# A change to a kernel

A Trainium2 kernel in raw Bass. Each change is traced through the code before it is run; then its result is given, and at the end why.

## The inputs

From the reference program:

~~~python
kernel_name = 'mk_conv_attn_hybrid_d2_conv_nhwc512_r4_12e8d4'
~~~

The reference program's inputs, by name, type and shape:

~~~text
x: float32 [8, 16, 16, 128]
L0_conv_Wf: float32 [128, 16]
L0_conv_bf: float32 [16]
L0_conv_Wg: float32 [128, 16]
L0_conv_bg: float32 [16]
L0_conv_Wh: float32 [128, 16]
L0_conv_bh: float32 [16]
L0_conv_Wv: float32 [16, 128]
L0_conv_bv: float32 [128]
L0_conv_gamma: float32 []
L1_attn_v: float32 [128, 1]
L1_attn_W1: float32 [128, 128]
L1_attn_W2: float32 [128, 128]
L1_attn_W3: float32 [128, 128]
L1_ffn_Wr: float32 [8, 128]
L1_ffn_br: float32 [8]
L1_ffn_W1: float32 [8, 128, 256]
L1_ffn_b1: float32 [8, 256]
L1_ffn_W2: float32 [8, 256, 128]
L1_ffn_b2: float32 [8, 128]
~~~

## The kernel

This version passes the check below. Parts that the changes do not touch are left out, as marked.

~~~python
from contextlib import ExitStack
import numpy as np
import concourse.bass as bass
from concourse import mybir
F32 = mybir.dt.float32
BF16 = mybir.dt.bfloat16
F16 = mybir.dt.float16
I32 = mybir.dt.int32
U32 = mybir.dt.uint32
ALU = mybir.AluOpType
ACT = mybir.ActivationFunctionType
AX_X = mybir.AxisListType.X
P = 128
B = 8
S = 256
D = 128
DH = 16
WIN = 5
OLD = WIN - 1
HALF = S // P
TS = 16
TILES = S // TS
E = 8
HID = 256
# ... lines 25 to 36 stand in the diff
    a = np.exp(np.log(1e-8) + NODE_H * np.arange(NODES)).astype(np.float32)
    h = np.float32(NODE_H)
    return a, h, float(np.sum(float(h) * np.tanh(a.astype(np.float64))))
def shape_constants():
# ... lines 41 to 52 stand in the diff
    x_tok_dram = x.rearrange("b h w c -> b (h w) c").rearrange("b (u p) c -> p (b u) c", p=P)
    out_dram = out.rearrange("b h w c -> b (h w) c")
    with ExitStack() as ctx:
        def sb(name, shape, dt=F32):
            return ctx.enter_context(nc.sbuf_tensor(name, shape, dt))
        def pair(name, shape, dt=F32):
            return [sb(f"{name}{i}", shape, dt) for i in range(2)]
        def sem(name):
            return ctx.enter_context(nc.semaphore(name))
        bank = [ctx.enter_context(nc.psum_tensor(f"bank{i}", [P, 512], F32)) for i in range(8)]
        cst = sb("cst", [P, 2 * P + 1 + E + W4])
        ident = cst[:, 0:P]
        fold_w = cst[:, P:2 * P]
        half_nodes = cst[0:NODES, 2 * P:2 * P + 1]
        iota8 = cst[:, 2 * P + 1:2 * P + 1 + E]
        g_init = cst[:, 2 * P + 1 + E:]
        w1 = sb("w1", [P, D])
        w2 = sb("w2", [P, D])
        w3 = sb("w3", [P, D])
        w13 = sb("w13", [P, D])
# ... lines 73 to 84 stand in the diff
        bhc = sb("bhc", [DH, 1])
        gam = sb("gam", [DH, 1])
        wv = sb("wv", [DH, P])
        bvc = sb("bvc", [P, 1])
        wr_rows = sb("wr_rows", [E, D])
        wrT = sb("wrT", [P, E])
        brb = sb("brb", [P, E])
        f1 = sb("f1", [P, E, HID])
        f2 = sb("f2", [P, UNITS, D])
        b1_rows = sb("b1_rows", [UNITS, P])
        b1T = sb("b1T", [P, UNITS])
        b2s = sb("b2s", [E, D])
        neghalf = sb("neghalf", [P, HALF])
        x_tok = sb("x_tok", [P, B * HALF, D])
        xT = sb("xT", [P, B, S])
# ... lines 100 to 116 left out
        hp = [sb(f"hp{i}", [P, S + WIN, B], F16) for i in range(2)]
        hst = pair("hst", [P, STG])
        hpst = [pair(f"hpst{i}_", [P, STG], F16) for i in range(2)]
        Tf = pair("Tf", [P, W5])
        Tp = [pair(f"Tp{i}_", [P, W5], F16) for i in range(2)]
        th = pair("th", [P, W5, 2])
        GF = pair("GF", [P, W4])
        Z = pair("Z", [NODES, W4])
        DE = pair("DE", [P, W5, 2])
        CC = pair("CC", [P, W5 + B, 2])
        Rp = [pair(f"Rp{i}_", [P, B], F16) for i in range(2)]
        yh = sb("yh", [P, B])
        ybuf = pair("ybuf", [P, TS, B])
        t2T = sb("t2T", [P, B, TS])
        acc = pair("acc", [P, D])
        mst = sb("mst", [P, 6])
        mmv = sb("mmv", [P, 2])
        mve = sb("mve", [P, 1])
        mrs = sb("mrs", [P, 1])
        xn = sb("xn", [P, D])
        xnT = [pair(f"xnT{i}_", [P, P], F16) for i in range(2)]
        lg = sb("lg", [P, E])
        top = sb("top", [P, 8])
        topi = sb("topi", [P, 8], U32)
        topf = sb("topf", [P, 8])
        mask0 = sb("mask0", [P, E])
        mask = sb("mask", [P, E])
# ... lines 144 to 153 stand in the diff
        psA = bank[0:2]
        psS = bank[2:4]
        psH = bank[4]
        psO = bank[5:7]
        psT = bank[7]
        ld_cst, ld_x, ld_w, ld_attn, ld_ffn = (sem(n) for n in ("ld_cst", "ld_x", "ld_w", "ld_attn", "ld_ffn"))
        prep = sem("prep")
        pads, init = sem("pads"), sem("init")
        xt_ps, xt_sb, xt_sb_act, fg_ps, fg_sb, hh_ps, hh_sb = (sem(n) for n in ("xt_ps", "xt_sb", "xt_sb_act", "fg_ps", "fg_sb", "hh_ps", "hh_sb"))
        wt_ps, wt_sb = sem("wt_ps"), sem("wt_sb")
        sc_ps, mx_done, exp_done, rs_done, pn_done = (sem(n) for n in ("sc_ps", "mx_done", "exp_done", "rs_done", "pn_done"))
        pt_ps, pt_sb, cx_ps, cx_sb, o_ps, t1_done = (sem(n) for n in ("pt_ps", "pt_sb", "cx_ps", "cx_sb", "o_ps", "t1_done"))
        tk_ps, bst_done, bmv_done, bve_done, brs_done, bnm_done = (
            sem(n) for n in ("tk_ps", "bst_done", "bmv_done", "bve_done", "brs_done", "bnm_done"))
        hn_done, ht_ps, ht_done = sem("hn_done"), sem("ht_ps"), sem("ht_done")
# ... lines 169 to 171 left out
        split, fsplit = sem("split"), sem("fsplit")
        projected = sem("projected")
        t1_ready = sem("t1_ready")
        tf_ready = sem("tf_ready")
        t2_ready = sem("t2_ready")
        score_ready = sem("score_ready")
# ... lines 178 to 181 left out
        r2_ready = sem("r2_ready")
        g_ready = sem("g_ready")
        f_ready = sem("f_ready")
        y_ready = sem("y_ready")
        yh_ready = sem("yh_ready")
        c_ready = sem("c_ready")
        d_ready = sem("d_ready")
        e_ready = sem("e_ready")
        t2_done, tok_ps, copied, stats, aggr, ve_done, rstd_done, xn_done, xn_ps, xnT_done, xnT2_done, lg_ps = (
            sem(n) for n in ("t2_done", "tok_ps", "copied", "stats", "aggr", "ve_done", "rstd_done", "xn_done",
                             "xn_ps", "xnT_done", "xnT2_done", "lg_ps"))
        lg_done, top_done, topi_done, topf_done, m0_done, mask_done, dl_done, ul_done, rl_done, r2_done, el_done = (
            sem(n) for n in ("lg_done", "top_done", "topi_done", "topf_done", "m0_done", "mask_done", "dl_done",
                             "ul_done", "rl_done", "r2_done", "el_done"))
        es_done, ers_done, comb_done, ct_ps, ct_done, b2_ps, b2_done = (
            sem(n) for n in ("es_done", "ers_done", "comb_done", "ct_ps", "ct_done", "b2_ps", "b2_done"))
# ... lines 198 to 204 stand in the diff
        def in5(ap):
            return ap.rearrange("p (w b) -> p w b", b=B)
        def over_tiles(eng, tile):
            for k in range(2):
                tile(k, TS * k, TS, True)
            with eng.Fori(0, (TILES - 2) // 2) as p:
                base = p * (2 * TS)
# ... lines 212 to 218 stand in the diff
            has, has2 = j >= 0 and not last, j2 >= 0
            unit = expert = None
            if i >= LEAD and has:
                unit = (j % 2, jb, i - LEAD)
            if i < LEAD and has2:
                unit = (j2 % 2, jb2, i - LEAD + UNITS)
            if i >= ACC_LAG and (i - ACC_LAG) % 2 == 0 and has:
                expert = (j % 2, jb, (i - ACC_LAG) // 2)
            if i < ACC_LAG and (i - ACC_LAG) % 2 == 0 and has2 and (i + TS - ACC_LAG) // 2 < E:
                expert = (j2 % 2, jb2, (i + TS - ACC_LAG) // 2)
            return ((j % 2, jb) if has else None), unit, expert
        @block.sync
        def _(sp):
            sp.dma_start(cst[:, :], consts).then_inc(ld_cst, 16)
            sp.dma_start(x_tok[:, :, :], x_tok_dram).then_inc(ld_x, 16)
            for dst, src in ((w1[:, :], W1), (w2[:, :], W2), (w3[:, :], W3), (vcol[:, :], v)):
                sp.dma_start(dst, src).then_inc(ld_w, 16)
            sp.dma_start(f1[:, :, :], F1.rearrange("e d h -> d e h")).then_inc(ld_ffn, 16)
# ... lines 237 to 240 left out
            staged = [(hT, hst, hst_loaded)] + [(hp[i], hpst[i], hpst_loaded[i]) for i in range(2)]
            for k in range(2):
                for src, dst, done in staged:
                    if k:
                        sp.wait_ge(done, 16)
                    sp.dma_start(dst[k][:, :], src[:, TS * k:TS * k + TS + WIN, :].rearrange("p t b -> p (t b)")
                                 ).then_inc(done, 16)
            def load(m, base):
                at = (base + TS) * B
                sp.wait_ge(th_ready, base + 1)
                for src, dst, done in staged:
                    flat = src[:, :, :].rearrange("p t b -> p (t b)")
                    sp.dma_start(dst[(m + 1) % 2][:, :], flat[:, bass.ds(at, STG)]).then_inc(done, 16)
            def store(j, base):
                end = base + TS
                sp.wait_ge(acc_done, end)
                sp.wait_ge(b2_done, end)
                sp.dma_start(out_dram[:, bass.ds(base, TS), :], acc[j % 2][:, :]).then_inc(stored, 16)
            load(1, TS)
            with sp.Fori(0, (TILES - 4) // 2) as p:
                base = p * (2 * TS)
                for m in (2, 3):
                    load(m, base + m * TS)
                    store(m - 2, base + (m - 2) * TS)
            load(TILES - 2, (TILES - 2) * TS)
            for j in range(TILES - 4, TILES):
                store(j, j * TS)
            sp.wait_ge(stored, (TILES + 1) * TS)
        @block.gpsimd
        def _(pool):
            for t in [hT] + hp:
                pool.memset(t[:, S:S + WIN, :], 0.0).then_inc(pads, 1)
            pool.memset(neghalf[:, :], -0.5).then_inc(pads, 1)
            pool.memset(acc[1][:, :], 0.0).then_inc(stored, TS)
            pool.wait_ge(pads, 4)
# ... lines 276 to 289 stand in the diff
                    jb = early[1]
                    pool.wait_ge(ve_done, jb + TS)
                    pool.tensor_tensor(mrs[:, :], mve[:, :], neghalf[:, 0:1], ALU.pow).then_inc(rstd_done, TS)
            over_tiles(pool, tile)
        @block.scalar
        def _(act):
            act.dma_start(wfg[:, 0:DH], Wf).then_inc(ld_attn, 16)
            act.dma_start(wfg[:, 32:32 + DH], Wg).then_inc(ld_attn, 16)
            act.dma_start(wh[:, :], Wh).then_inc(ld_attn, 16)
            act.dma_start(wv[:, :], Wv).then_inc(ld_attn, 16)
            act.dma_start(bfg[0:DH, :], bf.rearrange("(p o) -> p o", o=1)).then_inc(ld_attn, 16)
            act.dma_start(bfg[32:32 + DH, :], bg.rearrange("(p o) -> p o", o=1)).then_inc(ld_attn, 16)
            act.dma_start(bhc[:, :], bh.rearrange("(p o) -> p o", o=1)).then_inc(ld_attn, 16)
            act.dma_start(bvc[:, :], bv.rearrange("(p o) -> p o", o=1)).then_inc(ld_attn, 16)
            act.dma_start(gam[:, :], gamma.partition_broadcast(DH)).then_inc(ld_attn, 16)
            act.dma_start(brb[:, :], br.partition_broadcast(P)).then_inc(ld_ffn, 16)
# ... lines 306 to 308 left out
            for g in (1, 3):
                act.wait_ge(xt_ps, g + 1)
                act.copy(xT[:, 2 * g:2 * g + 2, :].rearrange("p b s -> p (b s)"), bank[g % 2][:, :]).then_inc(xt_sb_act, 1)
            act.wait_ge(hh_ps, 1)
            act.copy(hh[:, :, :].rearrange("p i d -> p (i d)"), bank[4][:, 0:B * HALF * DH]).then_inc(hh_sb, 1)
            def exp_rows(b):
# ... lines 315 to 317 left out
                for u in range(HALF):
                    act.activation(prob[b % 2][:, u, :], bank[b % 2][:, u * S:(u + 1) * S], ACT.Exp,
                                   bias=nmax[b % 2][:, u:u + 1], accum_out=esum[b % 2][:, u:u + 1]).then_inc(exp_done, 1)
            def copy_probT(b):
# ... lines 322 to 324 left out
                act.copy(probT[b % 2][:, :, :].rearrange("p j n -> p (j n)"), bank[2 + b % 2][:, :]).then_inc(pt_sb, 1)
            def normalise(b):
# ... lines 327 to 329 left out
                    act.wait_ge(ht_ps, b - 1)
                for u in range(HALF):
                    act.activation(hn[b % 2][:, u, :], bank[6][:, u * P:(u + 1) * P], ACT.Identity,
                                   bias=bnm[b % 2][:, u:u + 1], scale=brs[b % 2][:, u:u + 1]).then_inc(hn_done, 1)
            def copy_hT(b):
                act.wait_ge(ht_ps, b + 1)
                act.copy(hp[0][:, 0:S, b], bank[7][:, 0:S]).then_inc(h1_done, 1)
                act.copy(hT[:, 0:S, b], bank[7][:, 0:S]).then_inc(ht_done, 1)
            for i in range(B + 3):
                if i < B:
                    exp_rows(i)
                if 0 <= i - 1 < B:
                    copy_probT(i - 1)
                if 0 <= i - 2 < B:
                    normalise(i - 2)
# ... lines 345 to 352 stand in the diff
            tanh_of_item(1)
            act.wait_ge(z_ready, 1)
            act.activation(GF[1][0:NODES, :], Z[1][:, :], ACT.Tanh, bias=half_nodes, scale=half_nodes).then_inc(f_ready, 1)
            def tile(k, base, steps, chain):
                for i in range(steps):
                    first = k == 0 and i == 0
                    n = base + i
                    p = (i - 1) % 2
                    early, unit, _ = experts_step(k, base, i, k > TILES)
# ... lines 362 to 383 stand in the diff
            over_tiles(act, tile)
        @block.tensor
        def _(pe):
            pe.wait_ge(ld_cst, 16)
            pe.wait_ge(ld_x, 16)
            for g in range(4):
                if g >= 2:
                    pe.wait_ge((xt_sb, xt_sb_act)[g % 2], 1)
                for c in range(4):
                    mm = pe.transpose(bank[g % 2][:, c * P:(c + 1) * P], x_tok[:, 4 * g + c, :], ident)
                mm.then_inc(xt_ps, 1)
            pe.wait_ge(xt_sb, 2)
            pe.wait_ge(xt_sb_act, 2)
            pe.wait_ge(ld_attn, 16 * 9)
# ... lines 398 to 408 left out
            pe.transpose(bank[5][:, 0:E], wr_rows[:, :], ident[0:E, 0:E])
# ... lines 410 to 455 left out
                for u in range(HALF):
                    mm = pe.transpose(bank[7][:, u * P:(u + 1) * P], hn[b % 2][:, u, :], ident)
                mm.then_inc(ht_ps, 1)
            for i in range(B + 3):
                if i < B:
                    scores(i)
                if 0 <= i - 1 < B:
                    transpose_prob(i - 1)
                    context(i - 1)
                    project_out(i - 1)
                    transpose_t1(i - 1)
                if 0 <= i - 2 < B:
                    transpose_h(i - 2)
            for done in hpst_loaded:
# ... lines 470 to 494 stand in the diff
                    pe.transpose(psT[:, 0:P], t2T[:, :, :].rearrange("p b t -> p (b t)"), ident).then_inc(tok_ps, TS)
# ... lines 496 to 504 stand in the diff
                    mm.then_inc(lg_ps, TS)
# ... lines 506 to 512 stand in the diff
                for i in range(steps):
                    first = k == 0 and i == 0
# ... lines 515 to 537 stand in the diff
                        jp, jb, u = before
                        e, half = u // HH, u % HH
                        pe.wait_ge(gelu_done, jb + u + 1)
                        if half == 0 and not (k == 1 and e < 2):
                            pe.wait_ge(acc_done, jb + 2 * (e - 2) + 2)
                        mm = pe.matmul(psO[e % 2][:, 0:D], hid[u % 2][:, :], f2[:, u, :],
                                       start=(half == 0), stop=(half == HH - 1))
                        if half == HH - 1:
                            mm.then_inc(down_ps, 2)
                    if unit:
# ... lines 548 to 571 stand in the diff
            dve.tensor_tensor(w13[:, :], w1[:, :], w3[:, :], ALU.add).then_inc(prep, 1)
# ... lines 573 to 582 stand in the diff
            dve.tensor_copy(xT[:, 4:6, :].rearrange("p b s -> p (b s)"), bank[0][:, :]).then_inc(xt_sb, 1)
            dve.wait_ge(ld_attn, 16 * 9)
            for c in range(4):
                dve.wait_ge(fg_ps, c + 1)
                for dst, q in ((fT, 0), (gT, 32)):
                    dve.tensor_scalar(dst[:, 2 * c:2 * c + 2, :].rearrange("p b s -> p (b s)"),
                                      bank[2 + c % 2][q:q + DH, :], bfg[q:q + DH, 0:1], None, ALU.add
                                      ).then_inc(fg_sb, 1)
            dve.wait_ge(wt_ps, 1)
# ... lines 592 to 598 stand in the diff
                    dve.wait_ge(exp_done, 2 * (b - 1))
                dve.tensor_reduce(nmax[b % 2][:, :], bank[b % 2][:, :].rearrange("p (u m) -> p u m", u=HALF),
                                  AX_X, ALU.max, negate=True).then_inc(mx_done, 1)
            def normalise_prob(b):
                dve.wait_ge(exp_done, 2 * (b + 1))
                dve.reciprocal(rsum[b % 2][:, :], esum[b % 2][:, :]).then_inc(rs_done, 1)
                dve.wait_ge(rs_done, b + 1)
                for u in range(HALF):
                    ins = dve.tensor_scalar(prob[b % 2][:, u, :], prob[b % 2][:, u, :], rsum[b % 2][:, u:u + 1], None,
                                            ALU.mult)
                ins.then_inc(pn_done, 1)
            def context(b):
                dve.wait_ge(cx_ps, b + 1)
                if b >= 2:
                    dve.wait_ge(o_ps, b - 1)
                dve.tensor_scalar(ctxT[b % 2][:, :], bank[4][0:DH, 0:S], bhc[:, 0:1], gam[:, 0:1], ALU.add, ALU.mult
                                  ).then_inc(cx_sb, 1)
            def residual(b):
                dve.wait_ge(o_ps, b + 1)
                dve.scalar_tensor_tensor(t1T[:, :, b], bank[5][:, 0:S], bvc[:, 0:1], xT[:, b, :], ALU.add, ALU.add
                                         ).then_inc(t1_done, 1)
            def moments(b):
# ... lines 621 to 632 left out
                dve.tensor_scalar(bve[b % 2][:, :], bmv[b % 2][:, :, 1], EPS, None, ALU.add).then_inc(bve_done, 1)
# ... lines 634 to 636 left out
                dve.scalar_tensor_tensor(bnm[b % 2][:, :], bmv[b % 2][:, :, 0], -1.0, brs[b % 2][:, :], ALU.mult,
                                         ALU.mult).then_inc(bnm_done, 1)
            def second_part_h(b):
# ... lines 640 to 642 left out
                dve.tensor_tensor(hp[1][:, 0:S, b], bank[7][:, 0:S], hp[0][:, 0:S, b], ALU.subtract).then_inc(h2_done, 1)
# ... lines 644 to 653 left out
            for q in range(2):
                dve.memset(th[q][:, :, 0], 0.0).then_inc(init, 1)
                dve.memset(th[q][:, W4:W5, 1], 1.0).then_inc(init, 1)
                dve.memset(CC[q][:, :, :], 0.0).then_inc(init, 1)
                dve.memset(GF[q][NODES:P, :], 0.0).then_inc(init, 1)
                dve.memset(Z[q][:, :], 1.0).then_inc(z_ready if q == 1 else init, 1)
            dve.memset(Rp[0][0][:, :], 0.0).then_inc(r1_ready, 1)
            dve.memset(Rp[1][0][:, :], 0.0).then_inc(r2_ready, 1)
            dve.wait_ge(init, 9)
            dve.tensor_copy(GF[1][NODES:P, :], g_init[NODES:P, :]).then_inc(g_ready, 1)
            dve.wait_ge(tf_ready, 1)
            dve.wait_ge(t1_ready, 1)
            dve.tensor_tensor(Tp[1][1][:, :], Tf[1][:, :], Tp[0][1][:, :], ALU.subtract).then_inc(t2_ready, 1)
            dve.wait_ge(hst_loaded, 16)
            dve.tensor_copy(ybuf[0][:, 0, :], hst[0][:, 0:B]).then_inc(y_ready, 1)
            for side, ready in ((0, d_ready), (1, e_ready)):
                dve.tensor_scalar(DE[0][:, :, side].rearrange("p (w b) -> p w b", b=B), bc(hst[0][:, 0:B]), 0.5, None,
                                  ALU.mult).then_inc(ready, 1)
            def early_work(i, par, jb):
                n = jb + TS
                if i == 0:
                    dve.wait_ge(y_ready, n)
                    t1 = t1T[:, :, :].rearrange("p t b -> p (t b)")[:, bass.ds(jb * B, TS * B)]
                    dve.tensor_tensor(t2T[:, :, :].rearrange("p b t -> p t b"), in5(t1), ybuf[par][:, :, :], ALU.add
                                      ).then_inc(t2_done, TS)
# ... lines 679 to 687 stand in the diff
                    dve.wait_ge(aggr, n)
                    dve.tensor_scalar(mve[:, :], mmv[:, 1:2], EPS, None, ALU.add).then_inc(ve_done, TS)
                if i == 3:
                    dve.wait_ge(rstd_done, n)
# ... lines 692 to 726 stand in the diff
                    dve.reciprocal(ers[:, :], es[:, :]).then_inc(ers_done, TS)
                    dve.wait_ge(ers_done, n)
                    dve.wait_ge(mask_done, n)
                    dve.scalar_tensor_tensor(comb[par][:, :], el[:, :], ers[:, 0:1], mask[:, :], ALU.mult, ALU.mult
                                             ).then_inc(comb_done, TS)
# ... lines 732 to 744 stand in the diff
                    dve.wait_ge(comb_done, jb + TS)
# ... lines 746 to 752 stand in the diff
            def tile(k, base, steps, chain):
                for i in range(steps):
                    n = base + i
                    p, q = (i - 1) % 2, i % 2
                    early, _, expert = experts_step(k, base, i, k > TILES)
                    if chain and not (k == 0 and i == 0):
# ... lines 759 to 764 stand in the diff
                        mix(p, 0, B).then_inc(crit_ready, 1)
                        dve.scalar_tensor_tensor(Z[p][:, 0:W4 - B], th[p][0:NODES, B:W4, 1], -1.0,
                                                 th[p][0:NODES, B:W4, 1], ALU.mult, ALU.max).then_inc(z_ready, 1)
# ... lines 768 to 774 stand in the diff
                                                 ).then_inc(r2_ready, 1)
                        if i == 0:
                            dve.wait_ge(hst_loaded, base + TS)
                        y = ybuf[k % 2][:, i, :]
                        dve.scalar_tensor_tensor(y, attended, 0.0, hst[k % 2][:, i * B:(i + 1) * B], ALU.max, ALU.add
                                                 ).then_inc(y_ready, 1)
                        mix(p, B, W5).then_inc(c_ready, 1)
                        dve.wait_ge(y_ready, n + 1)
# ... lines 783 to 796 stand in the diff
        "L1_ffn_br", "L1_ffn_W1", "L1_ffn_b1", "L1_ffn_W2", "L1_ffn_b2"]
def kernel(**inputs):
    import numpy as _np
    import concourse.bacc as _bacc
    from concourse import mybir as _mybir
    from concourse.bass_utils import run_bass_kernel_spmd as _run
    nc = _bacc.Bacc("TRN2", target_bir_lowering=False, num_devices=1)
    arrays, args = {}, []
    for name in _INS:
        a = _np.ascontiguousarray(inputs[name])
        arrays[f"in_{name}_dram"] = a
        args.append(nc.dram_tensor(f"in_{name}_dram", a.shape, _mybir.dt.from_np(a.dtype), kind="ExternalInput").ap())
    c = shape_constants()
    arrays["shape_constants_dram"] = c
# ... lines 811 to 815 left out
~~~

## The check

Each version is built for the chip and then run in the instruction-level simulator with its race detector on. The run must end, and the outputs must be finite and agree with the reference within bounds. A version can fail by a data race, a semaphore race, a deadlock, NaN or inf, wrong values, a read of memory that it has not written, or a refusal by the build. The simulator fills memory that was never written with NaN and refuses most reads of bytes that still belong to an earlier tile.

## Change 1, to the kernel above

~~~diff
--- before.py
+++ after.py
@@ -25,12 +25,14 @@
 HH = HID // P
 UNITS = E * HH
 LEAD = 5
-ACC_LAG = 9
+ACC_LAG = 10
 W5 = WIN * B
 W4 = OLD * B
 HCOLS = (S + WIN) * B
 STG = (TS + WIN) * B
+B2_STEP = 13
 EPS = 1e-5
+WS = 64.0
 NODES = 64
 NODE_H = (np.log(22.0) - np.log(1e-8)) / (NODES - 1)
 def node_constants():
@@ -41,12 +43,12 @@
     a, h, _ = node_constants()
     c = np.zeros((P, 2 * P + 1 + E + W4), np.float32)
     c[:, 0:P] = np.eye(P)
-    c[0:NODES, P:2 * P] = h
+    c[0:NODES, P:2 * P] = h * np.float32(WS)
     c[NODES, P:2 * P] = 1.0
     c[0:NODES, 2 * P] = a / 2
     c[:, 2 * P + 1:2 * P + 1 + E] = np.arange(E)
     for j in range(OLD):
-        c[:, 2 * P + 1 + E + j * B:2 * P + 1 + E + (j + 1) * B] = -np.log(OLD - j)
+        c[:, 2 * P + 1 + E + j * B:2 * P + 1 + E + (j + 1) * B] = -np.log(OLD - j) * WS
     return c
 def build(nc, x, Wf, bf, Wg, bg, Wh, bh, Wv, bv, gamma, v, W1, W2, W3, Wr, br, F1, b1, F2, b2, consts, out):
     K0 = node_constants()[2]
@@ -73,12 +75,10 @@
         vcol = sb("vcol", [P, 1])
         vrep = sb("vrep", [P, P])
         def parts(name, n):
-            return [sb(f"{name}_{i}", [P, n], BF16) for i in range(3)]
+            return [sb(f"{name}_{i}", [P, n], F16) for i in range(2)]
         w2p, w3p, w13p, vp, nvp, wrp = (parts(n, P if n != "wrp" else E) for n in ("w2p", "w3p", "w13p", "vp", "nvp", "wrp"))
         f1p = parts("f1p", E * HID)
-        rest = sb("rest", [P, P])
-        rest_r = sb("rest_r", [P, E])
-        rest_f = sb("rest_f", [P, E * HID])
+        f1s = sb("f1s", [P, E * HID])
         wfg = sb("wfg", [P, 48])
         wh = sb("wh", [P, DH])
         bfg = sb("bfg", [48, 1])
@@ -144,10 +144,10 @@
         dl = sb("dl", [P, E])
         ul = sb("ul", [P, E])
         rl = sb("rl", [P, E])
-        r2 = sb("r2", [P, E])
         el = sb("el", [P, E])
         es = sb("es", [P, 1])
         ers = sb("ers", [P, 1])
+        r2 = sb("r2", [P, E])
         comb = pair("comb", [P, E])
         combT = sb("combT", [E, P])
         hid = pair("hid", [P, P])
@@ -198,7 +198,7 @@
         up_ps, gelu_done = sem("up_ps"), sem("gelu_done")
         down_ps, acc_done = sem("down_ps"), sem("acc_done")
         stored = sem("stored")
-        SPLITS = 4 * 4 + 3 + 4
+        SPLITS = 4 * 2 + 2 + 2
         block = ctx.enter_context(nc.Block())
         def bc(ap, n=WIN):
             return ap.unsqueeze(1).to_broadcast([P, n, B])
@@ -212,7 +212,7 @@
                 tile(2, base + 2 * TS, TS, True)
                 tile(3, base + 3 * TS, TS, True)
             tile(TILES, TS * TILES, TS, False)
-            tile(TILES + 1, TS * (TILES + 1), LEAD + ACC_LAG, False)
+            tile(TILES + 1, TS * (TILES + 1), ACC_LAG, False)
         def experts_step(k, base, i, last):
             j, jb = k - 1, base - TS
             j2, jb2 = k - 2, base - 2 * TS
@@ -276,14 +276,11 @@
             for b in range(B):
                 pool.wait_ge(bve_done, b + 1)
                 pool.tensor_tensor(brs[b % 2][:, :], bve[b % 2][:, :], neghalf[:, :], ALU.pow).then_inc(brs_done, 1)
-            whole = f1[:, :, :].rearrange("p e h -> p (e h)")
-            pool.tensor_copy(f1p[0][:, :], whole).then_inc(fsplit, 1)
+            pool.tensor_scalar(f1s[:, :], f1[:, :, :].rearrange("p e h -> p (e h)"), WS, None, ALU.mult).then_inc(fsplit, 1)
             pool.wait_ge(fsplit, 1)
-            pool.tensor_tensor(rest_f[:, :], whole, f1p[0][:, :], ALU.subtract).then_inc(fsplit, 1)
+            pool.tensor_copy(f1p[0][:, :], f1s[:, :]).then_inc(fsplit, 1)
             pool.wait_ge(fsplit, 2)
-            pool.tensor_copy(f1p[1][:, :], rest_f[:, :]).then_inc(fsplit, 1)
-            pool.wait_ge(fsplit, 3)
-            pool.tensor_tensor(f1p[2][:, :], rest_f[:, :], f1p[1][:, :], ALU.subtract).then_inc(fsplit, 1)
+            pool.tensor_tensor(f1p[1][:, :], f1s[:, :], f1p[0][:, :], ALU.subtract).then_inc(fsplit, 1)
             def tile(k, base, steps, chain):
                 early, _, _ = experts_step(k, base, 0, k > TILES)
                 if early:
@@ -345,8 +342,8 @@
                 if 0 <= i - 3 < B:
                     copy_hT(i - 3)
             def tanh_of_item(p):
-                act.activation(Tp[0][p][:, :], psA[p][:, 0:W5], ACT.Tanh).then_inc(t1_ready, 1)
-                act.activation(Tf[p][:, :], psA[p][:, 0:W5], ACT.Tanh).then_inc(tf_ready, 1)
+                act.activation(Tp[0][p][:, :], psA[p][:, 0:W5], ACT.Tanh, scale=1 / WS).then_inc(t1_ready, 1)
+                act.activation(Tf[p][:, :], psA[p][:, 0:W5], ACT.Tanh, scale=1 / WS).then_inc(tf_ready, 1)
             act.wait_ge(prep, 1)
             act.activation(ul[:, :], vrep[:, 0:E], ACT.Gelu)
             act.wait_ge(projected, 1)
@@ -362,22 +359,29 @@
                     if chain and not first:
                         act.wait_ge(projected, n + 1)
                         tanh_of_item(p)
-                    if early and i == 4:
-                        act.wait_ge(xn_ps, early[1] + TS)
-                        act.copy(xnT[0][early[0]][:, :], psT[:, 0:P]).then_inc(xnT_done, TS)
-                    if early and i == 7:
-                        act.wait_ge(dl_done, early[1] + TS)
-                        act.activation(ul[:, :], dl[:, :], ACT.Tanh, scale=0.5).then_inc(ul_done, TS)
                     _, before, _ = (experts_step(k, base, i - 1, k > TILES) if i else
                                     experts_step(k - 1, base - TS, TS - 1, k - 1 > TILES))
                     if before:
                         jp, jb, u = before
                         act.wait_ge(up_ps, jb + u + 1)
-                        act.activation(hid[u % 2][:, :], psH[:, 0:P], ACT.Gelu, bias=b1T[:, u:u + 1]
+                        act.activation(hid[u % 2][:, :], psH[:, 0:P], ACT.Gelu, bias=b1T[:, u:u + 1], scale=1 / WS
                                        ).then_inc(gelu_done, 1)
+                    if early:
+                        par, jb = early
+                        if i == 1:
+                            act.wait_ge(stats, jb + TS)
+                            if k >= 2:
+                                act.wait_ge(stored, jb)
+                            act.copy(acc[par][:, :], psT[:, 0:P]).then_inc(copied, TS)
+                        if i == 4:
+                            act.wait_ge(xn_ps, jb + TS)
+                            act.copy(xnT[0][par][:, :], psT[:, 0:P]).then_inc(xnT_done, TS)
+                        if i == 8:
+                            act.wait_ge(dl_done, jb + TS)
+                            act.activation(ul[:, :], dl[:, :], ACT.Tanh, scale=0.5).then_inc(ul_done, TS)
                     if chain and not first:
                         act.wait_ge(score_ready, n)
-                        act.activation(th[p][:, 0:W4, 1], psS[p][:, 0:W4], ACT.Tanh, bias=-K0 / 2, scale=0.5
+                        act.activation(th[p][:, 0:W4, 1], psS[p][:, 0:W4], ACT.Tanh, bias=-K0 / 2, scale=0.5 / WS
                                        ).then_inc(th_ready, 1)
                         act.wait_ge(z_ready, n + 1)
                         act.activation(GF[p][0:NODES, :], Z[p][:, :], ACT.Tanh, bias=half_nodes, scale=half_nodes).then_inc(f_ready, 1)
@@ -470,25 +474,16 @@
                 pe.wait_ge(done, 16)
             pe.wait_ge(exp_done, 2 * B)
             pe.wait_ge(split, SPLITS)
-            PRODUCTS = [(0, 0), (1, 0), (2, 0), (0, 1), (1, 1)]
-            def product(out, weight, data, start, stop, second=None):
-                for n, (i, j) in enumerate(PRODUCTS):
-                    if second and j == 1 and PRODUCTS[n - 1][1] == 0:
-                        pe.wait_ge(*second)
+            PRODUCTS = [(0, 0), (1, 0), (0, 1)]
+            def product(out, weight, data, start, stop, which=PRODUCTS):
+                for n, (i, j) in enumerate(which):
                     mm = pe.matmul(out, weight[i], data[j], start=(start and n == 0),
-                                   stop=(stop and n == len(PRODUCTS) - 1))
+                                   stop=(stop and n == len(which) - 1))
                 return mm
             w2w, w3w, w13w, vw, nvw = ([t[:, :] for t in w] for w in (w2p, w3p, w13p, vp, nvp))
             def targets(par, i):
                 return [hpst[j][par][:, i * B:(i + WIN) * B] for j in range(2)]
             product(psA[1][:, 0:W5], w2w, targets(0, 0), True, True).then_inc(projected, 1)
-            def open_item(i, par, n):
-                q = i % 2
-                pe.wait_ge(t2_ready, n + 1)
-                product(psS[q][:, 0:W4], nvw, [Tp[j][1 - q][:, B:W5] for j in range(2)], True, False)
-                product(psA[q][:, 0:W5], w2w, targets(par, i + 1), True, False)
-                product(in5(psA[q][:, 0:W5]), w13w, [bc(hpst[j][par][:, i * B:(i + 1) * B]) for j in range(2)],
-                        False, False)
             def early_work(i, par, jb):
                 if i == 0:
                     pe.wait_ge(t2_done, jb + TS)
@@ -496,9 +491,7 @@
                 if i == 3:
                     pe.wait_ge(xn_done, jb + TS)
                     pe.transpose(psT[:, 0:P], xn[:, :], ident).then_inc(xn_ps, TS)
-                if i == 4:
-                    pe.wait_ge(xnT_done, jb + TS)
-                    pe.wait_ge(xnT2_done, jb + TS)
+                if i == 5:
                     for n, (i3, j2) in enumerate(PRODUCTS):
                         mm = pe.matmul(psT[:, 0:E], xnT[j2][par][:, :], wrp[i3][:, :], start=(n == 0),
                                        stop=(n == len(PRODUCTS) - 1))
@@ -506,7 +499,7 @@
                 if i == 10:
                     pe.wait_ge(comb_done, jb + TS)
                     pe.transpose(psT[0:E, 0:P], comb[par][:, :], ident).then_inc(ct_ps, TS)
-                if i == 12:
+                if i == 11:
                     pe.wait_ge(ct_done, jb + TS)
                     pe.matmul(psT[:, 0:P], combT[:, :], b2s[:, :], start=True, stop=True).then_inc(b2_ps, TS)
             def tile(k, base, steps, chain):
@@ -515,23 +508,33 @@
                     n = base + i
                     p = (i - 1) % 2
                     early, unit, _ = experts_step(k, base, i, k > TILES)
+                    par, q = k % 2, i % 2
                     if chain and not first:
+                        relu = [bc(Rp[j][p][:, :]) for j in range(2)]
                         pe.wait_ge(r1_ready, n)
-                        product(in5(psA[p][:, 0:W5]), w3w, [bc(Rp[j][p][:, :]) for j in range(2)], False, True,
-                                second=(r2_ready, n)).then_inc(projected, 1)
+                        product(in5(psA[p][:, 0:W5]), w3w, relu, False, False, PRODUCTS[:2])
+                        pe.wait_ge(r2_ready, n)
+                        product(in5(psA[p][:, 0:W5]), w3w, relu, False, True, PRODUCTS[2:]).then_inc(projected, 1)
                         pe.wait_ge(f_ready, n)
                         pe.wait_ge(g_ready, n)
                         pe.matmul(psS[p][:, 0:W4], fold_w, GF[1 - p][:, :], start=False, stop=False)
+                        tanh4 = [Tp[j][p][:, 0:W4] for j in range(2)]
                         pe.wait_ge(t1_ready, n + 1)
-                        product(psS[p][:, 0:W4], vw, [Tp[j][p][:, 0:W4] for j in range(2)], False, True,
-                                second=(t2_ready, n + 1)).then_inc(score_ready, 1)
+                        product(psS[p][:, 0:W4], vw, tanh4, False, False, PRODUCTS[:2])
                     if chain:
                         if i == 0 and k > 0:
                             for done in hpst_loaded:
                                 pe.wait_ge(done, base + TS)
-                        open_item(i, k % 2, n)
-                    if early:
-                        early_work(i, *early)
+                        if first:
+                            pe.wait_ge(tf_ready, 1)
+                        product(psA[q][:, 0:W5], w2w, targets(par, i + 1), True, False)
+                        product(in5(psA[q][:, 0:W5]), w13w, [bc(hpst[j][par][:, i * B:(i + 1) * B]) for j in range(2)],
+                                False, False)
+                        pe.wait_ge(t2_ready, n + 1)
+                    if chain and not first:
+                        product(psS[p][:, 0:W4], vw, tanh4, False, True, PRODUCTS[2:]).then_inc(score_ready, 1)
+                    if chain:
+                        product(psS[q][:, 0:W4], nvw, [Tp[j][1 - q][:, B:W5] for j in range(2)], True, False)
                     _, before, _ = (experts_step(k, base, i - 1, k > TILES) if i else
                                     experts_step(k - 1, base - TS, TS - 1, k - 1 > TILES))
                     if before:
@@ -548,24 +551,24 @@
                         jp, jb, u = unit
                         if not before:
                             if k == 1 and u == 0:
-                                pe.wait_ge(fsplit, 4)
+                                pe.wait_ge(fsplit, 3)
                             else:
                                 pe.wait_ge(gelu_done, jb + u)
-                        product(psH[:, 0:P], [f1p[m][:, u * P:(u + 1) * P] for m in range(3)],
+                        if u == 0:
+                            pe.wait_ge(xnT_done, jb + TS)
+                            pe.wait_ge(xnT2_done, jb + TS)
+                        product(psH[:, 0:P], [f1p[m][:, u * P:(u + 1) * P] for m in range(2)],
                                 [xnT[m][jp][:, :] for m in range(2)], True, True).then_inc(up_ps, 1)
+                    if early:
+                        early_work(i, *early)
             over_tiles(pe, tile)
         @block.vector
         def _(dve):
-            def split3(whole, to, left, done):
-                dve.tensor_copy(to[0][:, :], whole).then_inc(split, 1)
+            def split2(whole, to, done):
+                dve.tensor_scalar(to[0][:, :], whole, WS, None, ALU.mult).then_inc(split, 1)
                 dve.wait_ge(split, done + 1)
-                dve.tensor_tensor(left, whole, to[0][:, :], ALU.subtract).then_inc(split, 1)
-                dve.wait_ge(split, done + 2)
-                dve.tensor_copy(to[1][:, :], left).then_inc(split, 1)
-                dve.wait_ge(split, done + 3)
-                dve.tensor_tensor(to[2][:, :], left, to[1][:, :], ALU.subtract).then_inc(split, 1)
-                dve.wait_ge(split, done + 4)
-                return done + 4
+                dve.scalar_tensor_tensor(to[1][:, :], whole, WS, to[0][:, :], ALU.mult, ALU.subtract).then_inc(split, 1)
+                return done + 2
             dve.memset(wfg[:, DH:32], 0.0)
             dve.wait_ge(ld_w, 16 * 4)
             dve.tensor_copy(vrep[:, :], vcol[:, 0:1].to_broadcast([P, P])).then_inc(prep, 1)
@@ -573,10 +576,11 @@
             dve.wait_ge(prep, 2)
             done = 0
             for whole, to in ((w2, w2p), (w3, w3p), (w13, w13p), (vrep, vp)):
-                done = split3(whole[:, :], to, rest[:, :], done)
-            for i in range(3):
+                done = split2(whole[:, :], to, done)
+            dve.wait_ge(split, done)
+            for i in range(2):
                 dve.tensor_scalar(nvp[i][:, :], vp[i][:, :], -1.0, None, ALU.mult).then_inc(split, 1)
-            done += 3
+            done += 2
             dve.wait_ge(xt_ps, 1)
             dve.tensor_copy(xT[:, 0:2, :].rearrange("p b s -> p (b s)"), bank[0][:, :]).then_inc(xt_sb, 1)
             dve.wait_ge(xt_ps, 3)
@@ -592,7 +596,7 @@
             dve.tensor_copy(wrT[:, :], bank[5][:, 0:E]).then_inc(prep, 1)
             dve.tensor_copy(b1T[:, :], bank[5][:, 64:64 + UNITS]).then_inc(wt_sb, 1)
             dve.wait_ge(prep, 3)
-            split3(wrT[:, :], wrp, rest_r[:, :], done)
+            split2(wrT[:, :], wrp, done)
             def row_max(b):
                 dve.wait_ge(sc_ps, b + 1)
                 if b >= 2:
@@ -679,9 +683,6 @@
                 if i == 1:
                     dve.wait_ge(tok_ps, n)
                     dve.bn_stats(mst[:, :], psT[:, 0:P]).then_inc(stats, TS)
-                    if not isinstance(jb, int) or jb >= TS:
-                        dve.wait_ge(stored, jb)
-                    dve.tensor_copy(acc[par][:, :], psT[:, 0:P]).then_inc(copied, TS)
                 if i == 2:
                     dve.wait_ge(stats, n)
                     dve.bn_aggr(mmv[:, :], mst[:, :]).then_inc(aggr, TS)
@@ -692,35 +693,36 @@
                     dve.wait_ge(copied, n)
                     dve.tensor_scalar(xn[:, :], acc[par][:, :], mmv[:, 0:1], mrs[:, 0:1], ALU.subtract, ALU.mult
                                       ).then_inc(xn_done, TS)
-                if i == 4:
+                if i == 5:
                     dve.wait_ge(xnT_done, n)
                     dve.tensor_tensor(xnT[1][par][:, :], psT[:, 0:P], xnT[0][par][:, :], ALU.subtract
                                       ).then_inc(xnT2_done, TS)
-                if i == 5:
+                if i == 6:
                     dve.wait_ge(lg_ps, n)
-                    dve.tensor_tensor(lg[:, :], psT[:, 0:E], brb[:, :], ALU.add).then_inc(lg_done, TS)
+                    dve.scalar_tensor_tensor(lg[:, :], psT[:, 0:E], 1 / WS, brb[:, :], ALU.mult, ALU.add
+                                             ).then_inc(lg_done, TS)
                     dve.wait_ge(lg_done, n)
                     dve.max(top[:, :], lg[:, :]).then_inc(top_done, TS)
-                if i == 6:
+                if i == 7:
                     dve.wait_ge(top_done, n)
+                    dve.max_index(topi[:, :], top[:, :], lg[:, :]).then_inc(topi_done, TS)
                     dve.tensor_scalar(dl[:, :], lg[:, :], top[:, 0:1], None, ALU.subtract).then_inc(dl_done, TS)
-                    dve.max_index(topi[:, :], top[:, :], lg[:, :]).then_inc(topi_done, TS)
                     dve.wait_ge(topi_done, n)
                     dve.tensor_copy(topf[:, :], topi[:, :]).then_inc(topf_done, TS)
-                if i == 7:
+                if i == 8:
                     dve.wait_ge(topf_done, n)
                     dve.tensor_scalar(mask0[:, :], iota8, topf[:, 0:1], None, ALU.is_equal).then_inc(m0_done, TS)
                     dve.wait_ge(m0_done, n)
                     dve.scalar_tensor_tensor(mask[:, :], iota8, topf[:, 1:2], mask0[:, :], ALU.is_equal, ALU.add
                                              ).then_inc(mask_done, TS)
-                if i == 8:
+                if i == 9:
                     dve.wait_ge(ul_done, n)
                     dve.tensor_scalar(rl[:, :], ul[:, :], -1.0, 1.0, ALU.mult, ALU.add).then_inc(rl_done, TS)
                     dve.wait_ge(rl_done, n)
                     dve.reciprocal(r2[:, :], rl[:, :]).then_inc(r2_done, TS)
                     dve.wait_ge(r2_done, n)
-                    dve.tensor_scalar(el[:, :], r2[:, :], 2.0, -1.0, ALU.mult, ALU.add).then_inc(el_done, TS)
-                if i == 9:
+                    dve.scalar_tensor_tensor(el[:, :], ul[:, :], 1.0, r2[:, :], ALU.add, ALU.mult).then_inc(el_done, TS)
+                if i == 10:
                     dve.wait_ge(el_done, n)
                     dve.reduce_sum(es[:, :], el[:, :], AX_X).then_inc(es_done, TS)
                     dve.wait_ge(es_done, n)
@@ -732,13 +734,17 @@
                 if i == 11:
                     dve.wait_ge(ct_ps, n)
                     dve.tensor_copy(combT[:, :], psT[0:E, 0:P]).then_inc(ct_done, TS)
-                if i == 13:
+                if i == B2_STEP:
                     dve.wait_ge(b2_ps, n)
-                    dve.wait_ge(acc_done, jb + 2 * ((i - ACC_LAG) // 2))
+                    dve.wait_ge(acc_done, jb + 2 * ((i - ACC_LAG + 1) // 2))
                     dve.tensor_tensor(acc[par][:, :], acc[par][:, :], psT[:, 0:P], ALU.add).then_inc(b2_done, TS)
             def mix(p, a, b):
                 flat = [t[p][:, a:b, :].rearrange("p c two -> p (c two)") for t in (CC, th, DE)]
                 return dve.tensor_tensor_scan(flat[0], flat[1], flat[2], 0.0, ALU.mult, ALU.add)
+            def halves(to, frm, side, by):
+                return dve.scalar_tensor_tensor(DE[to][:, :, side].rearrange("p (w b) -> p w b", b=B),
+                                                CC[frm][:, B:W5 + B, 1].rearrange("p (w b) -> p w b", b=B), by,
+                                                bc(yh[:, :]), ALU.mult, ALU.add)
             def add_expert(par, jb, e):
                 dve.wait_ge(down_ps, jb + 2 * (e + 1))
                 if e == 0:
@@ -746,7 +752,7 @@
                     dve.wait_ge(copied, jb + TS)
                 else:
                     dve.wait_ge(acc_done, jb + 2 * e)
-                if e == (13 - ACC_LAG) // 2:
+                if e == (B2_STEP + 1 - ACC_LAG) // 2:
                     dve.wait_ge(b2_done, jb + TS)
                 dve.scalar_tensor_tensor(acc[par][:, :], psO[e % 2][:, 0:D], comb[par][:, e:e + 1], acc[par][:, :],
                                          ALU.mult, ALU.add).then_inc(acc_done, 2)
@@ -759,6 +765,13 @@
                         dve.wait_ge(tf_ready, n + 1)
                         dve.tensor_tensor(Tp[1][p][:, :], Tf[p][:, :], Tp[0][p][:, :], ALU.subtract
                                           ).then_inc(t2_ready, 1)
+                        if not (k == 0 and i == 1):
+                            halves(p, q, 1, 0.5).then_inc(e_ready, 1)
+                    if early:
+                        early_work(i, *early)
+                    if expert:
+                        add_expert(*expert)
+                    if chain and not (k == 0 and i == 0):
                         dve.wait_ge(th_ready, n)
                         dve.wait_ge(d_ready, n)
                         dve.wait_ge(e_ready, n)
@@ -768,7 +781,7 @@
                         attended = CC[p][:, 0:B, 1]
                         dve.wait_ge(crit_ready, n)
                         dve.tensor_scalar(Rp[0][q][:, :], attended, 0.0, None, ALU.max).then_inc(r1_ready, 1)
-                        dve.tensor_scalar(GF[p][NODES:P, 0:W4 - B], psS[p][NODES:P, B:W4], -K0, 0.0, ALU.add, ALU.min
+                        dve.tensor_scalar(GF[p][NODES:P, 0:W4 - B], psS[p][NODES:P, B:W4], -K0 * WS, 0.0, ALU.add, ALU.min
                                           ).then_inc(g_ready, 1)
                         dve.wait_ge(r1_ready, n + 1)
                         dve.scalar_tensor_tensor(Rp[1][q][:, :], attended, 0.0, Rp[0][q][:, :], ALU.max, ALU.subtract
@@ -783,14 +796,7 @@
                         dve.tensor_scalar(yh[:, :], y, 0.5, None, ALU.mult).then_inc(yh_ready, 1)
                         dve.wait_ge(c_ready, n)
                         dve.wait_ge(yh_ready, n)
-                        for side, by, ready in ((0, -0.5, d_ready), (1, 0.5, e_ready)):
-                            dve.scalar_tensor_tensor(DE[q][:, :, side].rearrange("p (w b) -> p w b", b=B),
-                                                     CC[p][:, B:W5 + B, 1].rearrange("p (w b) -> p w b", b=B), by,
-                                                     bc(yh[:, :]), ALU.mult, ALU.add).then_inc(ready, 1)
-                    if early:
-                        early_work(i, *early)
-                    if expert:
-                        add_expert(*expert)
+                        halves(q, p, 0, -0.5).then_inc(d_ready, 1)
             over_tiles(dve, tile)
 _INS = ["x", "L0_conv_Wf", "L0_conv_bf", "L0_conv_Wg", "L0_conv_bg", "L0_conv_Wh", "L0_conv_bh", "L0_conv_Wv",
         "L0_conv_bv", "L0_conv_gamma", "L1_attn_v", "L1_attn_W1", "L1_attn_W2", "L1_attn_W3", "L1_ffn_Wr",
~~~

### Trace

1. Hunks in order.
- Constants: ACC_LAG 9→10, B2_STEP=13, WS=64. Fold and `g_init` columns are scaled by WS.
- `parts` becomes two F16 pieces; `rest*` go, `f1s` comes; `r2` moves; SPLITS=12.
- The last tile has ACC_LAG steps.
- Pool splits f1 in three operations.
- ACT: 1/WS scales; the copy psT→acc moves here (`copied`); the `ul` Tanh moves to i=8.
- PE: three products; `open_item` is inlined around the score; `early_work` goes to the end of the step; the xnT waits move to u==0.
- DVE: split2; router steps shift by one; new `el` formula; `halves` defers side 1; early and expert work come before the `th_ready` wait.

2. Scaling.
- psA holds 64 times the old sum, and `tanh_of_item` has `scale=1 / WS`.
- psS collects nvp and vp (scaled through `vrep`), fold rows `h * WS`, and row NODES=1.0 times g, where g = min(psS - K0*WS, 0) and `g_init` is scaled. ACT reads it with `scale=0.5 / WS` and bias -K0/2. All terms share one factor.
- psH is undone in the Gelu scale, leaving b1T unscaled; logits are undone by `1 / WS` before brb.
- `el` = (u+1)*r2 with r2 = 1/(1-u), equal to the old 2*r2-1.
- Dropping (1,1) loses about 2^-22 relative with two F16 pieces. No value fault appears.

3. Does `split` reach 12? Four split2 calls give 8, nvp gives 10, wr gives 12. Each second piece waits `done + 1`, and nvp sits behind `dve.wait_ge(split, done)`. Pool's fsplit gives 1, 2, 3, with waits on 1 and 2 between, and PE waits 3 at k==1, u==0. Nothing still asks for 4 in the printed lines. Space: f1s replaces rest_f at the same 8 KiB and third pieces vanish, so SBUF shrinks.

4. psT (bank 7) through a tile, where the movement is largest.
- i=0: PE transposes t2T at the step's end, `tok_ps`. i=1: DVE bn_stats. ACT waits `stats, jb + TS` before its copy, so the two readers never share the bank at once, which the Trainium skill's PSUM page counts as a collision.
- i=3: DVE waits `copied`, then xn; PE waits `xn_done` before overwriting.
- i=4: ACT copies xnT[0]. i=5: DVE waits `xnT_done` and subtracts.
- PE logits at i=5 lost their own waits. Does anything hold them? With LEAD=5, unit u=0 falls at i=5 under the same `has`, and `if u == 0` waits xnT_done and xnT2_done before `early_work` at the end of that step. Held.
- i=6 DVE reads logits; i=10 PE waits comb_done; i=11 DVE copies combT, PE waits ct_done; i=13 DVE reads b2. The next tile's transpose waits t2_done, which follows e=2's wait on `b2_done` at i=14.

5. Expert counts. e runs at i=10, 12, 14, then i=0..8 of the next tile give (i+6)//2 = 3..7. The last tile's 10 steps cover i=0..8; its units are u=11..15 with down matmuls at i=1..5. b2 at 13 waits acc_done jb+2*(4//2)=jb+4, which e=0 and e=1 supply. e==(14-10)//2=2 waits b2_done. These chain acc's updates.
PE's down for e at i=6+2e wants expert e-2, done by DVE at i=10+2(e-2)=6+2e, the same step. PE has already issued projected and score_ready in that step, and that expert needs down at i=7+2(e-2), earlier. No cycle.

6. acc written by ACT. At k=2, jb=16 and `stored` holds 16 from pool's memset of acc[1]. At k=3, jb=32 needs store(0), which sync issues after load(2) (th_ready 33, ACT step 33, in tile 2) and acc_done 16 (tile 2, i=8). ACT's step 49 precedes only load(3), which is after store(0) in the queue. At k=14, stored 208 is the memset plus stores 0..11, all issued before load(14). At k=16, 240 ends with store 13, which needs tile 15, i=8. Could store(j-1) fill the count? It needs experts at i=8 of the tile, behind DVE's wait on `copied` at i=3. It cannot.

7. Chain on PE.
- First step: tf_ready 1 is waited, psA[0] opened, t2_ready 1 waited, psS[0] opened from Tp[.][1].
- n=1: psA[0] closes, projected=2; fold into psS[0]; t1_ready 2; first two vw products; psA[1] opens, whose last reader (initial Tf) was covered by tf_ready 1.
- n=2: psA[0] reopens; its Tf reader at n=1 gave tf_ready 2, which DVE waited before t2_ready 2, which PE waited at n=1. A later n repeats this.
- psS[q] reopens after f_ready n and g_ready n, which cover step n-1's ACT and DVE readers of that bank.
Two groups are open at once, but in separate banks, so no `start` clears another's bits, the hazard the Trainium skill's PSUM page describes.

8. Deferred `halves`. e_ready starts at 1 from the preset DE[0]; n=1 waits 1 and skips. At n=2, halves(1,0,1) gives 2 and mix waits 2. d_ready gets 2 at the end of n=1. Operands CC[q] and yh were waited by c_ready and yh_ready at the end of the prior step; yh is rewritten later in this step, after `dve.wait_ge(e_ready, n)`. DE[p]'s previous mix finished under c_ready two steps back. Tile 1, i=1 is not skipped, since the condition names k==0.

9. Does DVE's new order block? Early work at step n asks PE for results of step n-1 (tok_ps, lg_ps, ct_ps) and ACT for i=4, 1 and 8 work. ACT at i=1 waits stats, issued before DVE waits th_ready. ACT at i=8 waits dl_done from i=7; DVE at i=9 waits ul_done. PE's end-of-step waits (t2_done, xn_done, comb_done, ct_done) are met by DVE early work of the same step, which, besides Pool's rstd_done and results of earlier steps, needs only PE's projected and ACT's Tanh of that step. Free of cycles.

10. Router buffers: `ul` is rewritten only after the next dl_done, after `el` read it; rl, r2 and el each have a wait between. hid[u%2] is rewritten after up_ps for u, which follows the down of u-1 on PE, whose matmuls complete in order. New forms take at most one PSUM tensor.

11. Weighing: several middle lines are left out, but every moved wait has a printed replacement. The riskiest access is ACT's copy of psT into acc, beside DVE's reads and the store; `act.wait_ge(stats, jb + TS)` and `act.wait_ge(stored, jb)` close it, and DVE's `copied` wait the other side. A pass is forecast, with small residual risk in unseen lines and in precision.

Verdict before the run: it passes the check (chance of passing: 87 in 100).

### Result

The version passed the check.

## Why change 1 passed

A near version failed with a data race:

~~~text
PsumBankConflict: PSUM bank conflict (core 0): DVE READ(bank7) and the earlier Activation READ(bank7) both use PSUM bank 7, partitions 0-31, and nothing orders them: the earlier instruction is Activation instruction #143 and engine DVE is only synchronized with Activation instructions through #142.
Prior Instruction I-468 : ACT TensorCopy out=[dt.float32@acc0_set:[[128, 128], [1, 128]]] in=[dt.float32@bank7_set:[[512, 128], [1, 128]]]  update:S[copied]+=16
Current Instruction I-3887 : DVE BNStats out=[dt.float32@mst_set:[[6, 128], [1, 6]]] in=[dt.float32@bank7_set:[[512, 128], [1, 128]]]  update:S[stats]+=16
~~~

From that version to this one:

~~~diff
--- before.py
+++ after.py
@@ -370,6 +370,6 @@
                         par, jb = early
                         if i == 1:
-                            act.wait_ge(tok_ps, jb + TS)
-                            if k > 2:
+                            act.wait_ge(stats, jb + TS)
+                            if k >= 2:
                                 act.wait_ge(stored, jb)
                             act.copy(acc[par][:, :], psT[:, 0:P]).then_inc(copied, TS)
~~~

The riskiest place is psT, `psT = bank[7]`. At i == 1 the tokens leave it twice: `dve.bn_stats(mst[:, :], psT[:, 0:P])` and the copy into `acc`. In the earlier passing kernel both stood on DVE, one in-order queue. The change moves the copy to ACT, so a semaphore must order two engines' reads of one bank.

The line that does so is `act.wait_ge(stats, jb + TS)`. The near version waited there on `tok_ps`, which DVE also waits for, so the copy and bn_stats were released together. The message names this pair: ACT copy I-468 into `acc0`, and BNStats I-3887, both reading bank 7. The deciding rule is in the message and in the Trainium skill's PSUM page alike: two engines on one bank and quadrant collide, reads against reads included. The near version was not run on a chip; by that page, the two reads raise an error and mostly return wrong data if they overlap in time.

The diff also turns `k > 2` into `k >= 2`. The loop body traces `tile(2, ...)` once for all its trips, so the near version gave that ACT copy into `acc[1]` no `stored` wait. The message does not name that pair; a second race there is likely, not run. In this version `act.wait_ge(stored, jb)` covers it.

The trace in hindsight. Step 4 decided it: it asked what keeps bn_stats and ACT's copy apart on bank 7 and closed it with `stats, jb + TS`. That wait is what the near version lacked. Step 6 closed the other differing line; its counts recompute: 16 at k=2, 32 at k=3, 208 at k=14 from the memset and stores 0..11, 240 at k=16. SPLITS is 4*2+2+2 = 12, and b2's wait is jb+4. The pass settles, for the simulator, the deadlock doubt of steps 5 and 9 and the precision doubt of steps 2 and 11. Step 11 admits left-out lines; step 3 relies on printed lines only for fsplit.

To carry over. When one of two PSUM reads of the same bank and quadrant moves from DVE to ACT, check that one of the two waits on the other read's completion, not merely on the matmul or transpose that feeds both. Where a loop body is traced once for many trips, test a Python guard on the tile index against every trip it stands for.
